# A change to a kernel

A Trainium2 kernel in Tile for eight cores. Each change is traced through the code before it is run; then its result is given, and at the end why.

## The inputs

From the reference program:

~~~python
kernel_name = 'mk_seq_postln_d1_jaxref_r8_f984d6'
_drawn_inputs = setup_float32
def setup_float32(seed: int=0):
    np.random.seed(seed)
    _w = jnp.asarray
    def _L0_attn_setup():
        import jax, jax.numpy as jnp
        import numpy as np
        B, T, C = (2, 256, 128)
        NH = 16
        HD = C // NH
        def build_alibi_bias(n_head, max_len):
            slopes = jnp.arange(1, n_head + 1, dtype=jnp.float32) / n_head
            ar = jnp.arange(max_len, dtype=jnp.float32)
            return slopes[:, None, None] * (ar[None, None, :] - ar[None, :, None])
        key = jax.random.key(0)
        ks = jax.random.split(key, 7)
        s = 0.02
        return {'x': jax.random.normal(ks[0], (B, T, C), dtype=jnp.float32), 'q_w': jax.random.normal(ks[1], (C, C), dtype=jnp.float32) * s, 'q_b': jnp.zeros((C,), dtype=jnp.float32), 'kv_w': jax.random.normal(ks[2], (C, 2 * C), dtype=jnp.float32) * s, 'kv_b': jnp.zeros((2 * C,), dtype=jnp.float32), 'o_w': jax.random.normal(ks[3], (C, C), dtype=jnp.float32) * s, 'o_b': jnp.zeros((C,), dtype=jnp.float32)}
    _L0_attn_in = _L0_attn_setup()
    def _L0_ffn_setup():
        import jax, jax.numpy as jnp
        import numpy as np
        TOP_K = 2
        def _ffn(x, gw, uw, dw):
            return jax.nn.silu(x @ gw.T) * (x @ uw.T) @ dw.T
        key = jax.random.key(0)
        ks = jax.random.split(key, 8)
        w = lambda k, shape: jax.random.normal(k, shape, jnp.float32) * 0.02
        return dict(x=jax.random.normal(ks[0], (4, 256, 128), jnp.float32), gate_w=w(ks[1], (8, 128)), expert_gate=w(ks[2], (8, 352, 128)), expert_up=w(ks[3], (8, 352, 128)), expert_down=w(ks[4], (8, 128, 352)), shared_gate=w(ks[5], (352, 128)), shared_up=w(ks[6], (352, 128)), shared_down=w(ks[7], (128, 352)))
    _L0_ffn_in = _L0_ffn_setup()
    _d = {'L0_attn_x': _L0_attn_in['x'], 'L0_attn_q_w': _L0_attn_in['q_w'], 'L0_attn_q_b': _L0_attn_in['q_b'], 'L0_attn_kv_w': _L0_attn_in['kv_w'], 'L0_attn_kv_b': _L0_attn_in['kv_b'], 'L0_attn_o_w': _L0_attn_in['o_w'], 'L0_attn_o_b': _L0_attn_in['o_b'], 'L0_ffn_gate_w': _L0_ffn_in['gate_w'], 'L0_ffn_expert_gate': _L0_ffn_in['expert_gate'], 'L0_ffn_expert_up': _L0_ffn_in['expert_up'], 'L0_ffn_expert_down': _L0_ffn_in['expert_down'], 'L0_ffn_shared_gate': _L0_ffn_in['shared_gate'], 'L0_ffn_shared_up': _L0_ffn_in['shared_up'], 'L0_ffn_shared_down': _L0_ffn_in['shared_down']}
    _x0 = _d['L0_attn_x']
    _d['L0_attn_x'] = jax.random.normal(jax.random.fold_in(jax.random.key(0), 1), (16, 512, 128), dtype=_x0.dtype)
    del _x0
    return _d
def setup_float32(seed=0):
    import zlib
    import numpy as np
    out = dict(_drawn_inputs(seed))
    spreads = {'L0_attn_q_b': (0.0, 0.8), 'L0_attn_kv_b': (0.0, 0.351), 'L0_attn_o_b': (0.0, 0.1)}
    factors = {'L0_attn_q_w': 8.0,
     'L0_ffn_gate_w': 8.0,
     'L0_ffn_expert_gate': 8.0,
     'L0_ffn_expert_up': 8.0,
     'L0_ffn_expert_down': 8.0,
     'L0_ffn_shared_gate': 5.908,
     'L0_ffn_shared_up': 5.853,
     'L0_ffn_shared_down': 5.877}
    for name, (base, spread) in spreads.items():
        noise = np.random.default_rng([zlib.crc32(name.encode()), seed]).standard_normal(out[name].shape)
        drawn = base * np.exp(spread * noise) if base else spread * noise
        out[name] = jnp.asarray(drawn.astype(out[name].dtype))
    for name, factor in factors.items():
        out[name] = (out[name] * factor).astype(out[name].dtype)
    return out
def setup_inputs():
    return {k: jnp.asarray(v).astype(jnp.bfloat16) for k, v in setup_float32(0).items()}
~~~

## The kernel

This version passes the check below. Lines that stand in the diff are not repeated here, as marked.

~~~python
import ml_dtypes
import numpy as np
from concourse import mybir
F32 = mybir.dt.float32
BF16 = mybir.dt.bfloat16
ACT = mybir.ActivationFunctionType
ALU = mybir.AluOpType
AX = mybir.AxisListType
from concourse.kernels.custom_comms.operand import get_peer_info
from concourse.libnrt import PhysicalAddress, logical_to_physical_core_id
C = 128
NH = 16
HD = 8
# ... lines 14 to 21 stand in the diff
def peer(arm, src, dst):
# ... lines 23 to 58 stand in the diff
        tc.psum_pool(name="psum", bufs=1) as pp,
    ):
        def mm(shape, dt, name):
            return pp.tile(shape, dt, name=name, tag="mm", bufs=3)
# ... lines 63 to 99 stand in the diff
        dn = cp.tile([128, 9, HID], BF16, name="dn")
        for t, sh, ex in (
            (gn, "L0_ffn_shared_gate", "L0_ffn_expert_gate"),
            (un, "L0_ffn_shared_up", "L0_ffn_expert_up"),
        ):
# ... lines 105 to 194 stand in the diff
                    accs[k][:, i % 2, h, 0:9],
                    p_ap,
                    vp[:, 4 * b + j, h, :],
                    start=first[k],
                    stop=(j == i),
                    skip_group_check=True,
                )
                first[k] = False
            for half in range(4):
                prs = pairs[2 * half : 2 * half + 2]
# ... lines 205 to 241 stand in the diff
                nc.vector.tensor_tensor(
                    ytok[:, 4 * b + 2 * k : 4 * b + 2 * k + 2, :].rearrange("p t (h d) -> p t h d", d=8),
                    accs[k][:, :, :, 0:8],
# ... lines 245 to 250 stand in the diff
            ve = wp.tile([128, 4], F32, name="ve", tag="ve", bufs=2)
            rs = wp.tile([128, 4], F32, name="rs", tag="rs", bufs=2)
            for t in range(4):
                nc.vector.bn_stats(st[:, t, :], z[:, t, :])
                nc.vector.bn_aggr(mv[:, t, :], st[:, t, :])
            nc.gpsimd.tensor_scalar(ve[:], mv[:, :, 1], 1e-5, None, ALU.add)
# ... lines 257 to 281 stand in the diff
                    pl[:, t, 0:E], x1T32[:, 512 * b + 128 * t : 512 * b + 128 * t + 128], gwt[:], start=True, stop=True
                )
            lg = wp.tile([128, 4, E], F32, name="lg", tag="lg", bufs=2)
            nc.vector.tensor_copy(lg[:], pl[:, :, 0:E])
            m8 = wp.tile([128, 4, 8], F32, name="m8", tag="m8", bufs=2)
            for t in range(4):
# ... lines 288 to 297 stand in the diff
            sm = wp.tile([128, 4, 1], F32, name="sm", tag="sm", bufs=2)
            nc.vector.tensor_reduce(sa[:], ex[:], AX.X, ALU.add)
            nc.vector.tensor_reduce(sm[:], em[:], AX.X, ALU.add)
            dn_ = wp.tile([128, 4, 1], F32, name="dn_", tag="dn_", bufs=2)
            nc.vector.scalar_tensor_tensor(dn_[:], sa[:], 1e-20, sm[:], ALU.mult, ALU.add)
# ... lines 303 to 323 stand in the diff
        def weights():
# ... lines 325 to 344 stand in the diff
                for t, (h0, hn) in enumerate(HT):
# ... lines 346 to 357 stand in the diff
                            h[:hn, 128 * i : 128 * i + 128],
                            dT[:hn, e, t, :],
                            start=(e == 0 and t == 0 and i == 0),
# ... lines 361 to 371 stand in the diff
            for arm in tc.SwitchCoreId([mybir.EngineType.Pool]):
                rank = arm.logical % 8
                base = arm.logical - rank
                if rank == 0:
                    total = 0
                    for r in range(1, 8):
                        total += bin(peer(arm, base + r, arm).peer_dma_mask).count("1")
                    cc.wait_entry_barrier(synchronizes=[every[:]])
# ... lines 380 to 398 stand in the diff
~~~

## The check

Each version is built for the chip and then run in the instruction-level simulator with its race detector on. The run must end, and the outputs must be finite and agree with the reference within bounds. A version can fail by a data race, a semaphore race, a deadlock, NaN or inf, wrong values, a read of memory that it has not written, or a refusal by the build. The simulator fills memory that was never written with NaN and refuses most reads of bytes that still belong to an earlier tile. Tile gives a tile its slot at its first write; tiles of one tag take their slots in the order in which the code first writes them, while other ready work may be reordered; a deadlock over slots is found when the kernel is built.

## Change 1, to the kernel above

~~~diff
--- before.py
+++ after.py
@@ -14,8 +14,10 @@
 E = 8
 HID = 352
 HT = [(0, 128), (128, 128), (256, 96)]
-KR = 28
+KR = 29
 SCALE = float(1.0 / np.sqrt(8.0))
+CAP = 64
+BOUND = 54.0
 RB = ("core_a", "core_b", "hbm")
 def input_shard_spec():
     return {"L0_attn_x": (RB, None, None)}
@@ -23,36 +25,43 @@
     def pa(a):
         return a.pa if hasattr(a, "pa") else PhysicalAddress.from_phys(logical_to_physical_core_id(a, arm.node_id_4), node_id=arm.node_id_4)
     return get_peer_info(pa(src), pa(dst))
-def _aug_tables():
+def _tables():
     pos = np.arange(512)
-    a, b, c = pos // 256, (pos // 16) % 16, pos % 16
-    qa = np.zeros((128, 4, 512), np.float32)
-    ka = np.zeros((128, 512), np.float32)
-    for j in range(4):
-        r = 32 * j + 8
-        ka[r] = 256 * a
-        ka[r + 1] = 16 * b + c
-        ka[r + 2 : r + 5] = 1.0
+    rt = np.zeros((20, 512), np.float32)
+    rt[0:2] = 1.0
+    rt[2], rt[3], rt[4] = pos // 256, (pos // 16) % 16, pos % 16
+    for s in range(1, 16):
+        rt[4 + s] = pos // 32 < s
+    lq = np.zeros((20, 4, 4, 32), np.float32)
+    lk = np.zeros((20, 4, 4, 32), np.float32)
+    for h in range(16):
+        q, k = lq[:, h // 4, h % 4], lk[:, h // 4, h % 4]
+        q[1, 8:10] = (h + 1) / 16.0
+        q[2, 10], q[3, 11], q[4, 12] = -16.0 * (h + 1), -1.0 * (h + 1), -(h + 1) / 16.0
+        k[2, 8], k[3, 9], k[4, 9] = 256.0, 16.0, 1.0
+        k[1, 10:13] = 1.0
+        k[1, 28] = 1.0
         for s in range(1, 16):
-            ka[r + 4 + s] = pos // 32 == s
-            qa[r + 4 + s] = -30000.0 * (pos // 32 < s)
-        for g in range(4):
-            h = 4 * g + j + 1
-            qa[r, g] = h / 16.0
-            qa[r + 1, g] = h / 16.0
-            qa[r + 2, g] = -16.0 * h * a
-            qa[r + 3, g] = -1.0 * h * b
-            qa[r + 4, g] = -h * c / 16.0
-    return qa.astype(ml_dtypes.bfloat16), ka.astype(ml_dtypes.bfloat16)
+            q[4 + s, 12 + s] = -30000.0
+            k[4 + s, 12 + s] = -1.0
+            k[5 + s if s < 15 else 1, 12 + s] = 1.0
+    return rt, lq.reshape(20, 512), lk.reshape(20, 512)
 def kernel(tc, ins, outs):
     nc = tc.nc
     x = ins["L0_attn_x"]
     out = outs[0]
-    qa_np, ka_np = _aug_tables()
-    qa_d = nc.inline_tensor(qa_np, name="qa_tab")
-    ka_d = nc.inline_tensor(ka_np, name="ka_tab")
-    id_d = nc.inline_tensor(np.eye(128).astype(ml_dtypes.bfloat16), name="id_tab")
-    id32_d = nc.inline_tensor(np.eye(128, dtype=np.float32), name="id32_tab")
+    bf = lambda a: np.ascontiguousarray(a).astype(ml_dtypes.bfloat16)
+    rt_np, lq_np, lk_np = _tables()
+    ar = np.arange(128)
+    upper = ar[:, None] > ar[None, :]
+    consts = np.concatenate(
+        [np.eye(128), ar[:, None] < ar[None, :], np.tile(np.arange(1, CAP + 1), (128, 1))], axis=1
+    )
+    c16_d = nc.inline_tensor(bf(consts), name="c16_tab")
+    rl_d = nc.inline_tensor(bf(np.stack([rt_np, lq_np, lk_np], axis=1)), name="rl_tab")
+    c32_np = np.concatenate([np.eye(128), ar[:, None] // 8 == np.arange(16)[None]], axis=1)
+    c32_d = nc.inline_tensor(c32_np.astype(np.float32), name="c32_tab")
+    cm_d = nc.inline_tensor(bf(np.stack([-1e30 * upper, -1e30 * upper.T], axis=1)), name="cm_tab")
     with (
         tc.sbuf_pool(name="const", bufs=1) as cp,
         tc.sbuf_pool(name="work", bufs=1) as wp,
@@ -63,37 +72,35 @@
         def acc(shape, name):
             return pp.tile(shape, F32, name=name, tag="acc", bufs=2)
         xtok = cp.tile([128, 8, C], BF16, name="xtok")
-        xv = x.rearrange("b (t p) c -> p b t c", p=128)
-        ident = cp.tile([128, 128], BF16, name="ident")
-        nc.sync.dma_start(out=xtok[:, 0:4, :], in_=xv[:, 0])
-        nc.scalar.dma_start(out=ident[:], in_=id_d[:, :])
+        xv = x.rearrange("b (p t) c -> b p (t c)", t=4)
+        nc.sync.dma_start(out=xtok[:, 0:4, :].rearrange("p t c -> p (t c)"), in_=xv[0])
+        c16 = cp.tile([128, 256 + CAP], BF16, name="c16")
+        nc.scalar.dma_start(out=c16[:], in_=c16_d[:, :])
+        ident, tri, iota = c16[:, 0:128], c16[:, 128:256], c16[:, 256 : 256 + CAP]
+        rl = cp.tile([128, 3, 512], BF16, name="rl")
+        nc.vector.memset(rl[:], 0.0)
         qw = cp.tile([C, C], BF16, name="qw")
         kvw = cp.tile([C, 2 * C], BF16, name="kvw")
-        nc.scalar.dma_start(out=qw[:], in_=ins["L0_attn_q_w"][:, :])
-        nc.sync.dma_start(out=kvw[:], in_=ins["L0_attn_kv_w"][:, :])
-        qa = cp.tile([128, 4, 512], BF16, name="qa")
-        ka = cp.tile([128, 512], BF16, name="ka")
-        nc.scalar.dma_start(out=ka[:], in_=ka_d[:, :])
-        nc.sync.dma_start(out=qa[:], in_=qa_d[:, :, :])
-        nc.sync.dma_start(out=xtok[:, 4:8, :], in_=xv[:, 1])
-        bq = cp.tile([128, 4], BF16, name="bq")
-        bk = cp.tile([128, 4], BF16, name="bk")
-        nc.gpsimd.memset(bq[:], 0.0)
-        nc.gpsimd.memset(bk[:], 0.0)
-        qbv = ins["L0_attn_q_b"].rearrange("(g j d) -> j d g", g=4, j=4)
-        kbv = ins["L0_attn_kv_b"][0:C].rearrange("(g j d) -> j d g", g=4, j=4)
-        for j in range(4):
-            nc.gpsimd.dma_start(out=bq[32 * j : 32 * j + 8, :], in_=qbv[j])
-            nc.gpsimd.dma_start(out=bk[32 * j : 32 * j + 8, :], in_=kbv[j])
+        nc.sync.dma_start(out=qw[:], in_=ins["L0_attn_q_w"][:, :])
+        nc.scalar.dma_start(out=kvw[:], in_=ins["L0_attn_kv_w"][:, :])
+        brow = cp.tile([1, 2, C], BF16, name="brow")
+        nc.sync.dma_start(out=brow[:, 0, :], in_=ins["L0_attn_q_b"][:].unsqueeze(0))
+        nc.scalar.dma_start(out=brow[:, 1, :], in_=ins["L0_attn_kv_b"][0:C].unsqueeze(0))
+        nc.sync.dma_start(out=rl[0:20], in_=rl_d[:, :, :])
+        nc.sync.dma_start(out=xtok[:, 4:8, :].rearrange("p t c -> p (t c)"), in_=xv[1])
+        bp = cp.tile([128, 2], BF16, name="bp")
+        c32 = cp.tile([128, 144], F32, name="c32")
         bv = cp.tile([128, C], BF16, name="bv")
         ob = cp.tile([128, C], BF16, name="ob")
+        nc.gpsimd.dma_start(out=bp[:, 0:1], in_=ins["L0_attn_q_b"][:].unsqueeze(1))
+        nc.gpsimd.dma_start(out=bp[:, 1:2], in_=ins["L0_attn_kv_b"][0:C].unsqueeze(1))
+        nc.gpsimd.dma_start(out=c32[:], in_=c32_d[:, :])
         nc.gpsimd.dma_start(out=bv[:], in_=ins["L0_attn_kv_b"][C : 2 * C].unsqueeze(0).to_broadcast([128, C]))
         nc.gpsimd.dma_start(out=ob[:], in_=ins["L0_attn_o_b"][:].unsqueeze(0).to_broadcast([128, C]))
+        ident32, headones = c32[:, 0:128], c32[:, 128:144]
         ow = cp.tile([C, C], BF16, name="ow")
+        gwn = cp.tile([E, C], BF16, name="gwn")
         nc.gpsimd.dma_start(out=ow[:], in_=ins["L0_attn_o_w"][:, :])
-        ident32 = cp.tile([128, 128], F32, name="ident32")
-        nc.gpsimd.dma_start(out=ident32[:], in_=id32_d[:, :])
-        gwn = cp.tile([E, C], BF16, name="gwn")
         nc.gpsimd.dma_start(out=gwn[:], in_=ins["L0_ffn_gate_w"][:, :])
         gn = cp.tile([128, 9, 3, C], BF16, name="gn")
         un = cp.tile([128, 9, 3, C], BF16, name="un")
@@ -105,90 +112,125 @@
             nc.sync.dma_start(out=t[:, 0, 0:2, :], in_=ins[sh][0:256, :].rearrange("(t p) c -> p t c", p=128))
             nc.sync.dma_start(out=t[:96, 0, 2, :], in_=ins[sh][256:352, :])
             for e0 in (0, 4):
-                nc.sync.dma_start(
-                    out=t[:, 1 + e0 : 5 + e0, 0, :],
-                    in_=ins[ex][e0 : e0 + 4, 0:128, :].rearrange("e p c -> p e c"),
-                )
-                nc.sync.dma_start(
-                    out=t[:, 1 + e0 : 5 + e0, 1, :],
-                    in_=ins[ex][e0 : e0 + 4, 128:256, :].rearrange("e p c -> p e c"),
-                )
-                nc.sync.dma_start(
-                    out=t[:96, 1 + e0 : 5 + e0, 2, :],
-                    in_=ins[ex][e0 : e0 + 4, 256:352, :].rearrange("e p c -> p e c"),
-                )
+                for k, (h0, hn) in enumerate(HT):
+                    nc.sync.dma_start(
+                        out=t[:hn, 1 + e0 : 5 + e0, k, :],
+                        in_=ins[ex][e0 : e0 + 4, h0 : h0 + hn, :].rearrange("e p c -> p e c"),
+                    )
         nc.sync.dma_start(out=dn[:, 0, :], in_=ins["L0_ffn_shared_down"][:, :])
         nc.sync.dma_start(out=dn[:, 1:9, :], in_=ins["L0_ffn_expert_down"].rearrange("e c h -> c e h"))
         wqe = cp.tile([C, 4, 4, 32], BF16, name="wqe")
         wke = cp.tile([C, 4, 4, 32], BF16, name="wke")
         nc.vector.memset(wqe[:], 0.0)
         nc.vector.memset(wke[:], 0.0)
-        nc.vector.tensor_copy(wqe[:, :, :, 0:8], qw[:].rearrange("c (g j d) -> c g j d", g=4, j=4))
-        nc.vector.tensor_copy(wke[:, :, :, 0:8], kvw[:, 0:C].rearrange("c (g j d) -> c g j d", g=4, j=4))
-        bqs = cp.tile([128, 4], F32, name="bqs")
-        bkf = cp.tile([128, 4], F32, name="bkf")
-        nc.gpsimd.tensor_scalar_mul(bqs[:], bq[:], SCALE)
-        nc.gpsimd.tensor_copy(bkf[:], bk[:])
-        augq = cp.tile([128, 4, 512], F32, name="augq")
-        augk = cp.tile([128, 4, 512], F32, name="augk")
-        for g in range(4):
-            nc.scalar.activation(augk[:, g, :], ka[:], ACT.Identity, bias=bkf[:, g : g + 1])
-            nc.gpsimd.tensor_scalar(augq[:, g, :], qa[:, g, :], bqs[:, g : g + 1], None, ALU.add)
-        xb = cp.tile([128, 8, C], F32, name="xb")
+        ones = cp.tile([128, 128], F32, name="ones")
+        nc.gpsimd.memset(ones[:], 1.0)
+        nhalf = cp.tile([128, 4], F32, name="nhalf")
+        nc.gpsimd.memset(nhalf[:], -0.5)
         vp = cp.tile([128, 8, NH, 9], BF16, name="vp")
         nc.gpsimd.memset(vp[:, :, :, 8:9], 1.0)
+        nc.vector.tensor_scalar(
+            wqe[:, :, :, 0:8], qw[:].rearrange("c (g j d) -> c g j d", g=4, j=4), SCALE, None, ALU.mult
+        )
+        nc.vector.tensor_copy(wke[:, :, :, 0:8], kvw[:, 0:C].rearrange("c (g j d) -> c g j d", g=4, j=4))
+        for n, sc in ((0, SCALE), (1, 1.0)):
+            nc.vector.tensor_scalar(
+                rl[0:1, 1 + n, :].rearrange("o (h r) -> o h r", r=32)[:, :, 0:8],
+                brow[:, n, :].rearrange("o (h d) -> o h d", d=8),
+                sc,
+                None,
+                ALU.mult,
+            )
+        xb = cp.tile([128, 8, C], F32, name="xb")
         gwt = cp.tile([C, E], F32, name="gwt")
-        nhalf = cp.tile([128, 4], F32, name="nhalf")
-        nc.gpsimd.memset(nhalf[:], -0.5)
+        every = cp.tile([128, 8, 8 * C], BF16, name="every")
         xT = cp.tile([C, 1024], BF16, name="xT")
-        qT = cp.tile([128, 2, 4, 512], BF16, name="qT")
-        kT = cp.tile([128, 2, 4, 512], BF16, name="kT")
-        for b in range(2):
+        qk = cp.tile([128, 2, 4, 2, 512], BF16, name="qk")
+        bad = cp.tile([128, 4], F32, name="bad")
+        safe = cp.tile([128, 2], F32, name="safe")
+        def project(b):
             pt = mm([128, 2048], BF16, "pt")
             for t in range(4):
-                nc.tensor.transpose(pt[:, 128 * t : 128 * t + 128], xtok[:, 4 * b + t, :], ident[:])
-            nc.vector.tensor_copy(xT[:, 512 * b : 512 * b + 512], pt[:, 0:512])
+                nc.tensor.transpose(pt[:, 128 * t : 128 * t + 128], xtok[:, 4 * b + t, :], ident)
+            nc.vector.tensor_copy(
+                xT[:, 512 * b : 512 * b + 512].rearrange("c (p t) -> c t p", t=4),
+                pt[:, 0:512].rearrange("c (t p) -> c t p", t=4),
+            )
             xs = xT[:, 512 * b : 512 * b + 512]
-            for g in range(4):
+            def group(g):
                 pq = mm([128, 2, 512], F32, "pq")
-                nc.tensor.matmul(pq[:, 0, :], wqe[:, g].rearrange("c j r -> c (j r)"), xs, start=True, stop=True)
-                nc.tensor.matmul(pq[:, 1, :], wke[:, g].rearrange("c j r -> c (j r)"), xs, start=True, stop=True)
-                nc.vector.scalar_tensor_tensor(qT[:, b, g, :], pq[:, 0, :], SCALE, augq[:, g, :], ALU.mult, ALU.add)
-                nc.vector.tensor_tensor(kT[:, b, g, :], pq[:, 1, :], augk[:, g, :], ALU.add)
-                if g == 0:
-                    pv = mm([128, 4, 256], F32, "pv")
-                    for t in range(4):
-                        nc.tensor.matmul(pv[:, t, 0:128], xs[:, 128 * t : 128 * t + 128], kvw[:, C : 2 * C], start=True, stop=True)
-                    nc.vector.tensor_tensor(
-                        vp[:, 4 * b : 4 * b + 4, :, 0:8],
-                        pv[:, :, 0:128].rearrange("p t (h d) -> p t h d", d=8),
-                        bv[:].rearrange("p (h d) -> p h d", d=8).unsqueeze(1).to_broadcast([128, 4, NH, 8]),
-                        ALU.add,
-                    )
+                for n, w in ((0, wqe), (1, wke)):
+                    nc.tensor.matmul(pq[:, n, :], w[:, g].rearrange("c j r -> c (j r)"), xs, start=True, stop=False)
+                    nc.tensor.matmul(pq[:, n, :], rl[:, 1 + n, 128 * g : 128 * g + 128], rl[:, 0, :], start=False, stop=True)
+                if b == 0 and g != 2:
+                    nc.scalar.copy(qk[:, b, g], pq[:])
+                else:
+                    nc.vector.tensor_copy(qk[:, b, g], pq[:])
+            pc = mm([128, 2, 512], F32, "pc")
+            nc.tensor.matmul(pc[:, 0, :], qw[:], xs, start=True, stop=True)
+            nc.tensor.matmul(pc[:, 1, :], kvw[:, 0:C], xs, start=True, stop=True)
+            m2 = wp.tile([128, 2], F32, name="m2", tag="m2", bufs=2)
+            nc.vector.tensor_reduce(m2[:], pc[:], AX.X, ALU.max, apply_absolute_value=True)
+            ba = wp.tile([128, 2], F32, name="ba", tag="ba", bufs=2)
+            nc.vector.tensor_scalar(ba[:], bp[:], 0.0, None, ALU.abs_max)
+            nc.vector.tensor_tensor(m2[:], m2[:], ba[:], ALU.add)
+            pr = wp.tile([128, 1], F32, name="pr", tag="pr", bufs=2)
+            nc.vector.scalar_tensor_tensor(pr[:], m2[:, 0:1], SCALE, m2[:, 1:2], ALU.mult, ALU.mult)
+            yield
+            group(0)
+            yield
+            pb = mm([128, 512], F32, "pb")
+            nc.tensor.matmul(pb[:, 0:16], pr[:].to_broadcast([128, 128]), headones, start=True, stop=True)
+            bm = wp.tile([128, 1], F32, name="bm", tag="bm", bufs=2)
+            nc.vector.tensor_reduce(bm[:], pb[:, 0:16], AX.X, ALU.max)
+            nc.vector.tensor_scalar(safe[:, b : b + 1], bm[:], BOUND, None, ALU.is_lt)
+            nc.vector.tensor_scalar(bad[:, b : b + 1], safe[:, b : b + 1], -1.0, 1.0, ALU.mult, ALU.add)
+            group(1)
+            yield
+            pv = mm([128, 4, 256], F32, "pv")
+            for t in range(4):
+                nc.tensor.matmul(pv[:, t, 0:128], xs[:, 128 * t : 128 * t + 128], kvw[:, C : 2 * C], start=True, stop=True)
+            nc.vector.tensor_tensor(
+                vp[:, 4 * b : 4 * b + 4, :, 0:8],
+                pv[:, :, 0:128].rearrange("p t (h d) -> p t h d", d=8),
+                bv[:].rearrange("p (h d) -> p h d", d=8).unsqueeze(1).to_broadcast([128, 4, NH, 8]),
+                ALU.add,
+            )
             nc.gpsimd.tensor_tensor(
                 xb[:, 4 * b : 4 * b + 4, :], xtok[:, 4 * b : 4 * b + 4, :], ob[:].unsqueeze(1).to_broadcast([128, 4, C]), ALU.add
             )
+            yield
+            group(2)
+            yield
+            group(3)
+            yield
         x1 = cp.tile([128, 8, C], F32, name="x1")
+        x1b = cp.tile([128, 8, C], BF16, name="x1b")
         x1T = cp.tile([C, 1024], BF16, name="x1T")
         x1T32 = cp.tile([C, 1024], F32, name="x1T32")
         ytok = cp.tile([128, 8, C], BF16, name="ytok")
         pairs = [(0, 1), (4, 5), (8, 9), (12, 13), (2, 3), (6, 7), (10, 11), (14, 15)]
-        def smm(ps_ap, b, h, j, q0, q1):
+        cm = cp.tile([128, 2, 128], BF16, name="cm")
+        def smm(ps_ap, b, h, j, q0, q1, exact):
             g, r = h // 4, 32 * (h % 4)
             nc.tensor.matmul(
                 ps_ap,
-                kT[r : r + KR, b, g, 128 * j : 128 * j + 128],
-                qT[r : r + KR, b, g, q0:q1],
+                qk[r : r + KR, b, g, 1, 128 * j : 128 * j + 128],
+                qk[r : r + KR, b, g, 0, q0:q1],
                 start=True,
-                stop=True,
+                stop=not exact,
+                skip_group_check=exact,
             )
+            if exact:
+                nc.tensor.matmul(ps_ap[:, 0:128], ident, cm[:, 0, :], start=False, stop=True, skip_group_check=True)
         def mask(ap):
             nc.gpsimd.affine_select(
                 out=ap, in_=ap, pattern=[[0, ap.shape[1]], [1, 128]], compare_op=ALU.is_ge, fill=0.0, base=0, channel_multiplier=-1
             )
-        def attention(b):
+        def attention(b, exact=False):
             accs = [acc([128, 2, NH, 16], f"pvacc{k}") for k in range(2)]
             first = [True, True]
+            scale = 1.0 if exact else safe[:, b : b + 1]
             def pvmm(p_ap, h, j, i):
                 k = i // 2
                 nc.tensor.matmul(
@@ -205,37 +247,40 @@
                 for pr in prs:
                     s = mm([128, 2, 512], F32, "s_a")
                     for n, h in enumerate(pr):
-                        smm(s[:, n, :], b, h, 0, 0, 512)
+                        smm(s[:, n, :], b, h, 0, 0, 512, exact)
                     p = wp.tile([128, 2, 512], BF16, name="p_a", tag="p", bufs=6)
-                    nc.scalar.activation(p[:], s[:], ACT.Exp)
+                    nc.scalar.activation(p[:], s[:], ACT.Exp, scale=scale)
                     mask(p[:, :, 0:128])
                     for n, h in enumerate(pr):
                         for i in range(4):
                             pvmm(p[:, n, 128 * i : 128 * i + 128], h, 0, i)
+                    yield
                     s = mm([128, 2, 512], F32, "s_b")
                     for n, h in enumerate(pr):
-                        smm(s[:, n, 0:384], b, h, 1, 128, 512)
-                        smm(s[:, n, 384:512], b, h, 3, 384, 512)
+                        smm(s[:, n, 0:384], b, h, 1, 128, 512, exact)
+                        smm(s[:, n, 384:512], b, h, 3, 384, 512, exact)
                     p = wp.tile([128, 2, 512], BF16, name="p_b", tag="p", bufs=6)
-                    nc.scalar.activation(p[:], s[:], ACT.Exp)
+                    nc.scalar.activation(p[:], s[:], ACT.Exp, scale=scale)
                     mask(p[:, :, 0:128])
                     mask(p[:, :, 384:512])
                     for n, h in enumerate(pr):
                         for i in range(1, 4):
                             pvmm(p[:, n, 128 * (i - 1) : 128 * i], h, 1, i)
                         pvmm(p[:, n, 384:512], h, 3, 3)
+                    yield
                 s = mm([128, 2, 2, 256], F32, "s_c")
                 for n in range(2):
                     for m, pr in enumerate(prs):
-                        smm(s[:, n, m, :], b, pr[n], 2, 256, 512)
+                        smm(s[:, n, m, :], b, pr[n], 2, 256, 512, exact)
                 p = wp.tile([128, 2, 2, 256], BF16, name="p_c", tag="p", bufs=6)
-                nc.scalar.activation(p[:], s[:], ACT.Exp)
+                nc.scalar.activation(p[:], s[:], ACT.Exp, scale=scale)
                 pm = p[:].rearrange("p n m q -> p (n m) q")
                 mask(pm[:, :, 0:128])
                 for n in range(2):
                     for m, pr in enumerate(prs):
                         for i in (2, 3):
                             pvmm(p[:, n, m, 128 * (i - 2) : 128 * (i - 1)], pr[n], 2, i)
+                yield
             for k in range(2):
                 rc = wp.tile([128, 2, NH, 1], F32, name="rc", tag="rc", bufs=2)
                 nc.vector.reciprocal(rc[:], accs[k][:, :, :, 8:9])
@@ -245,6 +290,31 @@
                     rc[:].to_broadcast([128, 2, NH, 8]),
                     ALU.mult,
                 )
+        def rowmax(b):
+            for i in range(4):
+                n = 128 * (i + 1)
+                for g in range(4):
+                    mt = wp.tile([128, 128], BF16, name="mt", tag="mt", bufs=2)
+                    nc.vector.memset(mt[:], 0.0)
+                    for j in range(4):
+                        r = 32 * j
+                        ps = mm([128, 512], F32, "ps_max")
+                        nc.tensor.matmul(
+                            ps[:, 0:n],
+                            qk[r : r + KR, b, g, 0, n - 128 : n],
+                            qk[r : r + KR, b, g, 1, 0:n],
+                            start=True,
+                            stop=False,
+                            skip_group_check=True,
+                        )
+                        nc.tensor.matmul(ps[:, n - 128 : n], ident, cm[:, 1, :], start=False, stop=True, skip_group_check=True)
+                        rm = wp.tile([128, 1], F32, name="rm", tag="rm", bufs=2)
+                        nc.vector.tensor_reduce(rm[:], ps[:, 0:n], AX.X, ALU.max)
+                        nc.vector.tensor_scalar(mt[:, r + 28 : r + 29], rm[:], -1.0, None, ALU.mult)
+                    pt = mm([128, 2048], BF16, "pt_max")
+                    nc.tensor.transpose(pt[:, 0:128], mt[:], ident)
+                    dst = qk[:, b, g, 0, n - 128 : n]
+                    nc.vector.tensor_tensor(dst, dst, pt[:, 0:128], ALU.add)
         def layernorm(z, dst, t0):
             st = wp.tile([128, 4, 6], F32, name="st", tag="st", bufs=2)
             mv = wp.tile([128, 4, 2], F32, name="mv", tag="mv", bufs=2)
@@ -257,25 +327,35 @@
             nc.gpsimd.tensor_tensor(rs[:], ve[:], nhalf[:], ALU.pow)
             for t in range(4):
                 nc.vector.tensor_scalar(dst[:, t0 + t, :], z[:, t, :], mv[:, t, 0:1], rs[:, t : t + 1], ALU.subtract, ALU.mult)
-        xe = cp.tile([C, 9, 1024], BF16, name="xe")
-        def post(b):
+        xe = cp.tile([C, 9, 512], BF16, name="xe")
+        S = cp.tile([128, 2, 4, E, CAP], BF16, name="S")
+        Sw = cp.tile([128, 2, E, 4, CAP], BF16, name="Sw")
+        xg = cp.tile([C, 2, E, 4, CAP], BF16, name="xg")
+        SwT = cp.tile([128, 2, 2, E, 128], BF16, name="SwT")
+        def post(b, exact=False):
             pt = mm([128, 2048], BF16, "pty")
             for t in range(4):
-                nc.tensor.transpose(pt[:, 128 * t : 128 * t + 128], ytok[:, 4 * b + t, :], ident[:])
+                nc.tensor.transpose(pt[:, 128 * t : 128 * t + 128], ytok[:, 4 * b + t, :], ident)
             yT = wp.tile([C, 512], BF16, name="yT", tag="yT", bufs=2)
             nc.vector.tensor_copy(yT[:], pt[:, 0:512])
+            yv = yT[:].rearrange("c (p t) -> c t p", t=4)
+            yield
             po = mm([128, 2, 512], F32, "po")
             for t in range(4):
-                nc.tensor.matmul(po[:, 0, 128 * t : 128 * t + 128], yT[:, 128 * t : 128 * t + 128], ow[:], start=True, stop=True)
+                nc.tensor.matmul(po[:, 0, 128 * t : 128 * t + 128], yv[:, t, :], ow[:], start=True, stop=True)
             z = wp.tile([128, 4, C], F32, name="z", tag="z", bufs=2)
             nc.vector.tensor_tensor(z[:], po[:, 0, :].rearrange("p (t c) -> p t c", c=C), xb[:, 4 * b : 4 * b + 4, :], ALU.add)
             layernorm(z, x1, 4 * b)
+            if not exact:
+                nc.gpsimd.tensor_copy(x1b[:, 4 * b : 4 * b + 4, :], x1[:, 4 * b : 4 * b + 4, :])
+            yield
             pt1 = mm([128, 1024], F32, "pt1")
             for t in range(4):
-                nc.tensor.transpose(pt1[:, 128 * t : 128 * t + 128], x1[:, 4 * b + t, :], ident32[:])
+                nc.tensor.transpose(pt1[:, 128 * t : 128 * t + 128], x1[:, 4 * b + t, :], ident32)
             sl = slice(512 * b, 512 * b + 512)
+            nc.vector.tensor_copy(x1T32[:, sl], pt1[:, 0:512])
             nc.vector.tensor_copy(x1T[:, sl], pt1[:, 0:512])
-            nc.vector.tensor_copy(x1T32[:, sl], pt1[:, 0:512])
+            yield
             pl = mm([128, 4, 256], F32, "pl")
             for t in range(4):
                 nc.tensor.matmul(
@@ -288,10 +368,27 @@
                 nc.vector.max(m8[:, t, :], lg[:, t, :])
             d = wp.tile([128, 4, E], F32, name="d", tag="d", bufs=2)
             nc.vector.tensor_tensor(d[:], lg[:], m8[:, :, 0:1].to_broadcast([128, 4, E]), ALU.subtract)
-            msk = wp.tile([128, 4, E], F32, name="msk", tag="msk", bufs=2)
+            msk = wp.tile([128, 4, E], BF16, name="msk", tag="msk", bufs=2)
             nc.vector.tensor_tensor(msk[:], lg[:], m8[:, :, 1:2].to_broadcast([128, 4, E]), ALU.is_ge)
             ex = wp.tile([128, 4, E], F32, name="ex", tag="ex", bufs=2)
             nc.scalar.activation(ex[:], d[:], ACT.Exp)
+            yield
+            if not exact:
+                pos = mm([128, 4, E], F32, "pos")
+                nc.tensor.matmul(
+                    pos[:].rearrange("p t e -> p (t e)"), tri, msk[:].rearrange("p t e -> p (t e)"), start=True, stop=True
+                )
+                q1 = wp.tile([128, 4, E, 1], BF16, name="q1", tag="q1", bufs=2)
+                nc.vector.scalar_tensor_tensor(q1[:, :, :, 0], pos[:], 1.0, msk[:], ALU.add, ALU.mult)
+                for t2 in range(2):
+                    nc.vector.tensor_tensor(
+                        S[:, b, 2 * t2 : 2 * t2 + 2],
+                        iota.unsqueeze(1).unsqueeze(1).to_broadcast([128, 2, E, CAP]),
+                        q1[:, 2 * t2 : 2 * t2 + 2].to_broadcast([128, 2, E, CAP]),
+                        ALU.is_equal,
+                    )
+                nc.vector.tensor_scalar(q1[:, :, :, 0], q1[:, :, :, 0], CAP + 0.5, None, ALU.is_gt)
+                nc.vector.tensor_reduce(bad[:, 2 + b : 3 + b], q1[:, :, :, 0], AX.XY, ALU.add)
             em = wp.tile([128, 4, E], F32, name="em", tag="em", bufs=2)
             nc.vector.tensor_tensor(em[:], ex[:], msk[:], ALU.mult)
             sa = wp.tile([128, 4, 1], F32, name="sa", tag="sa", bufs=2)
@@ -303,21 +400,54 @@
             nc.vector.reciprocal(dn_[:], dn_[:])
             w = wp.tile([128, 4, E], BF16, name="w", tag="w", bufs=2)
             nc.vector.tensor_tensor(w[:], em[:], dn_[:].to_broadcast([128, 4, E]), ALU.mult)
-            for e2 in range(4):
-                pw = mm([128, 2, 512], F32, "pw")
-                for n in range(2):
-                    e = 2 * e2 + n
-                    for t in range(4):
+            yield
+            if not exact:
+                for t in range(4):
+                    nc.gpsimd.tensor_tensor(
+                        Sw[:, b, :, t, :], S[:, b, t], w[:, t, :].unsqueeze(2).to_broadcast([128, E, CAP]), ALU.mult
+                    )
+                for t2 in range(2):
+                    px = mm([128, 2, 512], F32, "px")
+                    for n in range(2):
+                        t = 2 * t2 + n
                         nc.tensor.matmul(
-                            pw[:, n, 128 * t : 128 * t + 128],
-                            w[:, t, e : e + 1].to_broadcast([128, 128]),
-                            ident[:],
-                            start=True,
-                            stop=True,
+                            px[:, n, :], x1b[:, 4 * b + t, :], S[:, b, t].rearrange("p e s -> p (e s)"), start=True, stop=True
                         )
-                nc.vector.tensor_tensor(
-                    xe[:, 1 + 2 * e2 : 3 + 2 * e2, sl], pw[:], x1T[:, sl].unsqueeze(1).to_broadcast([128, 2, 512]), ALU.mult
-                )
+                    nc.scalar.copy(
+                        xg[:, b, :, 2 * t2 : 2 * t2 + 2, :].rearrange("c e t s -> c t e s"),
+                        px[:].rearrange("c t (e s) -> c t e s", s=CAP),
+                    )
+                    yield
+                for e4 in range(2):
+                    ps = mm([128, 4, 2, 256], BF16, "psw")
+                    for n in range(4):
+                        e = 4 * e4 + n
+                        for t2 in range(2):
+                            nc.tensor.transpose(
+                                ps[:, n, t2, 0:128],
+                                Sw[:, b, e, 2 * t2 : 2 * t2 + 2, :].rearrange("p t s -> p (t s)"),
+                                ident,
+                            )
+                    nc.vector.tensor_copy(
+                        SwT[:, b, :, 4 * e4 : 4 * e4 + 4, :].rearrange("p t e q -> p e t q"), ps[:, :, :, 0:128]
+                    )
+                    yield
+            else:
+                for e2 in range(4):
+                    pw = mm([128, 2, 512], F32, "pw")
+                    for n in range(2):
+                        e = 2 * e2 + n
+                        for t in range(4):
+                            nc.tensor.matmul(
+                                pw[:, n, 128 * t : 128 * t + 128],
+                                w[:, t, e : e + 1].to_broadcast([128, 128]),
+                                ident,
+                                start=True,
+                                stop=True,
+                            )
+                    nc.vector.tensor_tensor(
+                        xe[:, 1 + 2 * e2 : 3 + 2 * e2, :], pw[:], x1T[:, sl].unsqueeze(1).to_broadcast([128, 2, 512]), ALU.mult
+                    )
         gT = cp.tile([C, 9, HID], BF16, name="gT")
         uT = cp.tile([C, 9, HID], BF16, name="uT")
         dT = cp.tile([128, 9, 3, C], BF16, name="dT")
@@ -325,20 +455,40 @@
             pg = mm([128, 2048], BF16, "pgw")
             nc.tensor.transpose(pg[:, 0:E], gwn[:], ident[0:E, 0:E])
             nc.vector.tensor_copy(gwt[:], pg[:, 0:E])
-            k = 0
+            yield
             for e in range(9):
                 for n, dst in ((gn, gT), (un, uT)):
                     pt = mm([128, 2048], BF16, "ptw")
                     for t, (h0, hn) in enumerate(HT):
                         nc.tensor.transpose(pt[:, h0 : h0 + hn], n[:hn, e, t, :], ident[:hn, :hn])
                     nc.vector.tensor_copy(dst[:, e, :], pt[:, 0:HID])
+                yield
                 pt = mm([128, 2048], BF16, "ptw")
                 for t, (h0, hn) in enumerate(HT):
-                    nc.tensor.transpose(pt[:hn, 128 * t : 128 * t + 128], dn[:, e, h0 : h0 + hn], ident[:])
+                    nc.tensor.transpose(pt[:hn, 128 * t : 128 * t + 128], dn[:, e, h0 : h0 + hn], ident)
                 nc.vector.tensor_copy(dT[:, e, 0:2, :], pt[:, 0:256].rearrange("p (t c) -> p t c", c=C))
                 nc.vector.tensor_copy(dT[:96, e, 2, :], pt[:96, 256:384])
+                yield
+            for k in range(4):
+                nc.gpsimd.memset(every[:, 2 * k : 2 * k + 2, :], 0.0)
+                yield
         fin = cp.tile([128, 8, C], BF16, name="fin")
-        def ffn(b):
+        good = cp.tile([128, 1], F32, name="good")
+        def gate_up(units, hn, width):
+            gu = mm([128, 2, 512], F32, "gu")
+            for n, (wg, wu, rhs) in enumerate(units):
+                nc.tensor.matmul(gu[:hn, 0, width * n : width * (n + 1)], wg, rhs, start=True, stop=True)
+            for n, (wg, wu, rhs) in enumerate(units):
+                r2 = rhs[1] if isinstance(rhs, tuple) else rhs
+                nc.tensor.matmul(gu[:hn, 1, width * n : width * (n + 1)], wu, r2, start=True, stop=True)
+            return gu
+        def act_mul(gu, hn, name, bufs):
+            sg = wp.tile([128, 512], BF16, name="sg", tag="sg", bufs=3)
+            nc.scalar.activation(sg[:hn], gu[:hn, 0, :], ACT.Silu)
+            h = wp.tile([128, 512], BF16, name=name, tag=name, bufs=bufs)
+            nc.vector.tensor_tensor(h[:hn], sg[:hn], gu[:hn, 1, :], ALU.mult)
+            return h
+        def ffn_dense(b):
             sl = slice(512 * b, 512 * b + 512)
             a = acc([128, 4, C], "ffnacc")
             for e in range(9):
@@ -346,12 +496,9 @@
                     gu = mm([128, 2, 512], F32, "gu")
                     nc.tensor.matmul(gu[:hn, 0, :], gT[:, e, h0 : h0 + hn], x1T[:, sl], start=True, stop=True)
                     nc.tensor.matmul(
-                        gu[:hn, 1, :], uT[:, e, h0 : h0 + hn], x1T[:, sl] if e == 0 else xe[:, e, sl], start=True, stop=True
-                    )
-                    sg = wp.tile([128, 512], BF16, name="sg", tag="sg", bufs=3)
-                    nc.scalar.activation(sg[:hn], gu[:hn, 0, :], ACT.Silu)
-                    h = wp.tile([128, 512], BF16, name="h", tag="h", bufs=3)
-                    nc.vector.tensor_tensor(h[:hn], sg[:hn], gu[:hn, 1, :], ALU.mult)
+                        gu[:hn, 1, :], uT[:, e, h0 : h0 + hn], x1T[:, sl] if e == 0 else xe[:, e, :], start=True, stop=True
+                    )
+                    h = act_mul(gu, hn, "h", 4)
                     for i in range(4):
                         nc.tensor.matmul(
                             a[:, i, :],
@@ -361,11 +508,73 @@
                             stop=(e == 8 and t == 2),
                             skip_group_check=True,
                         )
+            xv1 = x1[:, 4 * b : 4 * b + 4, :]
+            nc.vector.tensor_tensor(xv1, a[:], xv1, ALU.add)
+        def ffn(b):
+            sl = slice(512 * b, 512 * b + 512)
+            hs = []
+            for t, (h0, hn) in enumerate(HT):
+                gu = gate_up([(gT[:, 0, h0 : h0 + hn], uT[:, 0, h0 : h0 + hn], x1T[:, sl])], hn, 512)
+                hs.append(act_mul(gu, hn, "hs", 3))
+            ysb = wp.tile([128, E, 2, C], BF16, name="ysb", tag="ysb", bufs=2)
+            for e2 in range(4):
+                h01 = []
+                xs = [xg[:, b, 2 * e2 + n].rearrange("c t s -> c (t s)") for n in range(2)]
+                for n in range(2):
+                    e = 1 + 2 * e2 + n
+                    gu = gate_up(
+                        [(gT[:, e, 128 * t : 128 * t + 128], uT[:, e, 128 * t : 128 * t + 128], xs[n]) for t in range(2)], 128, 256
+                    )
+                    h01.append(act_mul(gu, 128, "h", 4))
+                gu = gate_up([(gT[:, 1 + 2 * e2 + n, 256:352], uT[:, 1 + 2 * e2 + n, 256:352], xs[n]) for n in range(2)], 96, 256)
+                h2 = act_mul(gu, 96, "h2", 2)
+                y = acc([128, 2, 2, C], "y")
+                for n in range(2):
+                    e = 1 + 2 * e2 + n
+                    for p in range(2):
+                        for t, (h0, hn) in enumerate(HT):
+                            lhs = h2[:hn, 256 * n + 128 * p :][:, 0:128] if t == 2 else h01[n][:, 256 * t + 128 * p :][:, 0:128]
+                            nc.tensor.matmul(
+                                y[:, n, p, :],
+                                lhs,
+                                dT[:hn, e, t, :],
+                                start=(n == 0 and p == 0 and t == 0),
+                                stop=(t == 2),
+                                skip_group_check=True,
+                            )
+                nc.vector.tensor_copy(ysb[:, 2 * e2 : 2 * e2 + 2], y[:])
+            a = mm([128, 2, 512], F32, "a2")
+            for t, (h0, hn) in enumerate(HT):
+                for i in range(4):
+                    nc.tensor.matmul(
+                        a[:, i % 2, 128 * (i // 2) : 128 * (i // 2) + 128],
+                        hs[t][:hn, 128 * i : 128 * i + 128],
+                        dT[:hn, 0, t, :],
+                        start=(t == 0 and i < 2),
+                        stop=False,
+                        skip_group_check=True,
+                    )
+            for e in range(E):
+                for i in range(4):
+                    r = 64 * (i % 2)
+                    nc.tensor.matmul(
+                        a[:, i % 2, 128 * (i // 2) : 128 * (i // 2) + 128],
+                        SwT[r : r + 64, b, i // 2, e, :],
+                        ysb[r : r + 64, e, i // 2, :],
+                        start=False,
+                        stop=(e == E - 1),
+                        skip_group_check=True,
+                    )
             z = wp.tile([128, 4, C], F32, name="z2", tag="z", bufs=2)
-            nc.vector.tensor_tensor(z[:], a[:], x1[:, 4 * b : 4 * b + 4, :], ALU.add)
+            nc.vector.scalar_tensor_tensor(
+                z[:].rearrange("p (k n) c -> p n k c", n=2),
+                a[:, :, 0:256].rearrange("p n (k c) -> p n k c", c=C),
+                good[:],
+                x1[:, 4 * b : 4 * b + 4, :].rearrange("p (k n) c -> p n k c", n=2),
+                ALU.mult,
+                ALU.add,
+            )
             layernorm(z, fin, 4 * b)
-        every = cp.tile([128, 8, 8 * C], BF16, name="every")
-        nc.gpsimd.memset(every[:], 0.0)
         def send(cc, sem, b):
             sl = slice(4 * C * b, 4 * C * b + 4 * C)
             src = fin[:].rearrange("p t c -> p (t c)")[:, sl]
@@ -380,19 +589,59 @@
                     cc.wait_inc(sem, total, acquire=[every[:]])
                 else:
                     info = peer(arm, arm, base)
-                    cc.remote_dma(every[:, rank, sl], src, remote_sem=sem, pid=info.peer_pid, routing_id=info.peer_routing_id, dma_engine_mask=info.peer_dma_mask)
-        attention(0)
-        attention(1)
-        weights()
-        post(0)
-        post(1)
+                    cc.remote_dma(
+                        every[:, rank, sl],
+                        src,
+                        remote_sem=sem,
+                        pid=info.peer_pid,
+                        routing_id=info.peer_routing_id,
+                        dma_engine_mask=info.peer_dma_mask,
+                    )
+        def run(gen):
+            for _ in gen:
+                pass
+        def interleave(main, fill):
+            for _ in main:
+                next(fill, None)
+            return fill
+        def chain(*gens):
+            for g in gens:
+                yield from g
+        p0 = project(0)
+        run(p0)
+        wgen = weights()
+        fill = chain(project(1), wgen)
+        interleave(attention(0), fill)
+        fill = chain(fill, post(0))
+        interleave(attention(1), fill)
+        run(fill)
+        run(post(1))
+        pf = mm([128, 512], F32, "pf")
+        nc.tensor.matmul(pf[:, 0:4], ones[:], bad[:], start=True, stop=True)
+        nbad = cp.tile([128, 1], F32, name="nbad")
+        nc.vector.tensor_reduce(nbad[:], pf[:, 0:4], AX.X, ALU.add)
+        nc.vector.tensor_scalar(good[:], nbad[:], 0.5, None, ALU.is_lt)
+        flag = cp.tile([1, 1], mybir.dt.int32, name="flag")
+        nc.vector.tensor_scalar(flag[:], nbad[0:1, :], 0.5, None, ALU.is_gt)
+        _, (flag_rv,) = nc.values_load_multi_w_load_instructions(flag[:], min_val=0, max_val=1)
+        with tc.If(flag_rv > 0):
+            nc.sync.dma_start(out=cm[:], in_=cm_d[:, :, :])
+            for b in range(2):
+                rowmax(b)
+                run(attention(b, True))
+                run(post(b, True))
+                ffn_dense(b)
         ffn(0)
         ffn(1)
-        ov = out.rearrange("(r b) (t p) c -> p r b t c", r=8, p=128)
+        ov = out.rearrange("(r b) (p t) c -> p r b (t c)", r=8, t=4)
+        ev = every[:].rearrange("p r (b f) -> p r b f", b=2)
         for b in range(2):
-            nc.scalar.dma_start(out=ov[:, 0, b], in_=fin[:, 4 * b : 4 * b + 4, :])
+            nc.scalar.dma_start(out=ov[:, 0, b], in_=fin[:, 4 * b : 4 * b + 4, :].rearrange("p t c -> p (t c)"))
         with tc.collective(replica_groups=[list(range(8))], shared_outs=[every[:]], sems=2) as cc:
             send(cc, cc.sems[0], 0)
             send(cc, cc.sems[1], 1)
-        for r in range(1, 8):
-            nc.sync.dma_start(out=ov[:, r].rearrange("p b t c -> p (b t) c"), in_=every[:, r, :].rearrange("p (t c) -> p t c", c=C))
+        for b in range(2):
+            for k, r in enumerate((1, 3, 5, 7)):
+                r1 = min(r + 2, 8)
+                eng = nc.sync if k % 2 == 0 else nc.scalar
+                eng.dma_start(out=ov[:, r:r1, b], in_=ev[:, r:r1, b])
~~~

### Trace

1. Hunks in order.
- KR 28→29, CAP, BOUND; `_tables` gives rt/lq/lk (20 rows).
- Inline tables c16, rl, c32, cm.
- Token order becomes `(p t)`; loads of rl, brow, bp, c32.
- wqe scaled; bias written into rl; `project` is a generator writing qk, safe, bad, vp through mm tiles, and xb.
- `smm`/`attention` gain exact and scale; `rowmax` is new.
- `post` gains the gather (S, Sw, xg, SwT).
- `weights` yields; `every` is cleared in four pieces.
- `ffn_dense` beside a slot-based `ffn`; tags h, hs, h2, ysb; y on tag acc, a2 on tag mm.
- The tail: interleaving, flag, `tc.If`, regrouped output DMAs.

2. Tables. For head h, `q[1, 8:10]` with `rt[1]=1` gives (h+1)/16 in rows 8 and 9; k row 8 = 256a, row 9 = 16b+c. Rows 10 to 12 of q are -16(h+1)a, -(h+1)b, -(h+1)c/16 against 1. The sum is (h+1)/16·(kpos-qpos), as before. For s=1, q row 13 is -30000·(qblk<1); k row 13 is -(blk<1)+(blk<2), which is blk==1. For s=15, the last term is `rt[1]`, giving 1-(blk<15). The last row index is 4+15=19, inside 20. Row 28 of q is 0, of k is 1, so KR=29 adds 0 until rowmax. The highest row read is 96+29=125 <128. Matches.

3. Who fills rl? `nc.vector.memset(rl[:], 0.0)` covers all 128 partitions, the DMA fills rows 0:20, and `tensor_scalar(rl[0:1, 1 + n, :]...)` puts the biases in row 0, columns 0:8 of each 32, where `rt[0]=1`. The K=128 matmul reads only written bytes. SCALE now sits in wqe and the q bias, so q is scaled once; `group` copies without scaling. An extra bf16 rounding of the weights is the only difference.

4. Token order. xtok[p,t] is token 4p+t; transposed column 128t+p goes through `"c (p t) -> c t p"` to xT column 4p+t, so xT is in sequence order. V uses `xs[:, 128t...]`, natural, and so is ytok. `yv[:, t, :]` picks tokens 4p+t for po, matching xb, x1, fin and `ov = ...(p t) c`. Closed consistently at the output.

5. Does exp without a maximum overflow? `pr` per channel is SCALE·max|q|·max|k|, with bias maxima added. headones sums eight channels per head; the broadcast lhsT puts the sums on every partition. Under 54, a causal score is at most 54. Inside an anticausal 32-block the alibi adds at most 31, so exp(85)≈8e36 is finite in fp32 and bf16, then `affine_select` fills 0. The diagonal term is at least exp(-54), so the reciprocal is finite. With q standard deviation near 1.8 and k near 0.23, typical maxima 7.5 and 1.2 give about 8·7.5·1.2·0.354≈25, below 54. An unsafe batch gets scale 0, and finite data.

6. PSUM and row tiles in attention. mm has three slots of 4 KiB (six banks), acc two of 2 KiB: eight banks. Pair (0,1) writes rows 0 and 32 to banks n=0 and 1; s_c puts heads 0 and 4, both row 0, in bank 0. One row tile per bank holds. pq opens and closes each bank's group before the next.

7. Gather. `tri[k,m]=k<m`, so pos counts earlier selected tokens and q1=(pos+1)·msk, at most 128, exact in bf16. S marks slot s where iota 1..64 equals q1; unselected 0 never matches. About 32 of 128 tokens pick an expert, far from 64; otherwise `is_gt 64.5` raises bad. px is x1bᵀS, [C, (e s)], and xg is written in the matching permuted view. Unused slots are zero columns: silu(0)·0=0. All of xg is written over t2=0,1.

8. SwT. Transposing Sw's (t s) 128 columns gives row 64·(t%2)+s; psw is bf16 like its input, 4096 bytes. The copy orders (e,t,q) on both sides. All of t2 and e4 are covered.

9. ffn slots. gu with width 256 holds t=0,1 of one expert, so `h01[n][:, 256 * t + 128 * p :]` is right; the 96-row part holds n=0,1, so `256 * n + 128 * p` is right. y starts only at n=p=t=0, one bank; later column ranges find clear bits and overwrite, as the Trainium skill's PSUM page says for groups at disjoint columns. a2: `start=(t == 0 and i < 2)` clears banks 0 and 1 once; i=2,3 overwrite their clear columns.

10. Do the K=64 matmuls of a2 collide? The PSUM page makes writes at the same time from different row tiles of one tiling mode into one bank and 32-partition quadrant an error. No bank ever sees both row tiles. The earlier hs matmuls use K=128 or 96, which occupy both halves' rows, so they are not independent row tiles. ysb rows 64(i%2)+s at `i // 2` match y's p chunk. z's view `(k n)` equals t=2k+n. One PSUM input, scalar `good` in SBUF.

11. Generators. attention yields 4·(2·2+1)=20 times. project(1) yields 6, leaving 14 of weights' 23 during attention(0); the remaining 9 and post(0)'s 9 make 18 <20. Thus project(1) is traced before attention(1), and gwt (weights' first yield) before post(0). attention(0)'s division is traced before its generator ends, ahead of post(0).

12. Slot deadlock? No mm tile stays unread across a yield: s, pq, pv, px and psw each have their reader before it. pos is first written after msk, which needs only pl. pvacc tiles of b=1 wait for the divisions of b=0, traced earlier. hs uses three of three, released by a2(0), which precedes gu of ffn(1) in mm order. h has two live of four; y alternates on acc. No held slot waits on a later one.

13. The branch. bad's four columns are written by project(0/1) and post(0/1). `ones`ᵀ·bad sums them; flag is 0 for these inputs. cm is written inside the If before use, and only there is it read. xe likewise. With flag 0, good=1 and x1 is untouched. How the register load is synchronised is the helper's affair; its lines are not printed.

14. Space: const about 151,100 bytes; work: p 12,288, sg/h/hs/h2 12,288, ysb 8,192, z and yT 6,144, small tiles under 4 KiB; about 193,000 of some 212,900 usable. Fits.

15. Output. `every` is fully cleared by four memsets before `wait_entry_barrier(synchronizes=[every[:]])`. r ranges 1:3, 3:5, 5:7, 7:8 cover 1..7 for both b; ov and ev slices are both [128, n, 512].

16. Weighing: no certain fault emerged. Residual risks are rounding that flips a router choice, and the builder's handling of the If. The riskiest access is the K=64 accumulation into a2, closed by `a[:, i % 2, ...]` paired with `r = 64 * (i % 2)`. The forecast is a pass.

Verdict before the run: it passes the check (chance of passing: 77 in 100).

### Result

The version was refused by the build.

~~~text
AssertionError: scalar_tensor_tensor: in1 lowers to [[1024, 128], [128, 2], [256, 2], [1, 128]], which has 3 free dimensions of more than one element; the compiler back end takes at most two besides the partition dimension (contiguous dimensions merge: slice or rearrange the operand so that they do, or issue one scalar_tensor_tensor per outer index) (the compiler back end: "ScalarTensorTensor instruction requires 2D or 3D inputs")
~~~

## Why change 1 failed

Another version passed the same check. Against the failing version:

~~~diff
--- before.py
+++ after.py
@@ -172,7 +172,7 @@
             m2 = wp.tile([128, 2], F32, name="m2", tag="m2", bufs=2)
             nc.vector.tensor_reduce(m2[:], pc[:], AX.X, ALU.max, apply_absolute_value=True)
             ba = wp.tile([128, 2], F32, name="ba", tag="ba", bufs=2)
-            nc.vector.tensor_scalar(ba[:], bp[:], 0.0, None, ALU.abs_max)
+            nc.vector.tensor_reduce(ba[:], bp[:].unsqueeze(2), AX.X, ALU.max, apply_absolute_value=True)
             nc.vector.tensor_tensor(m2[:], m2[:], ba[:], ALU.add)
             pr = wp.tile([128, 1], F32, name="pr", tag="pr", bufs=2)
             nc.vector.scalar_tensor_tensor(pr[:], m2[:, 0:1], SCALE, m2[:, 1:2], ALU.mult, ALU.mult)
@@ -566,14 +566,11 @@
                         skip_group_check=True,
                     )
             z = wp.tile([128, 4, C], F32, name="z2", tag="z", bufs=2)
-            nc.vector.scalar_tensor_tensor(
-                z[:].rearrange("p (k n) c -> p n k c", n=2),
-                a[:, :, 0:256].rearrange("p n (k c) -> p n k c", c=C),
-                good[:],
-                x1[:, 4 * b : 4 * b + 4, :].rearrange("p (k n) c -> p n k c", n=2),
-                ALU.mult,
-                ALU.add,
-            )
+            zv = z[:].rearrange("p (k n) c -> p n k c", n=2)
+            xv1 = x1[:, 4 * b : 4 * b + 4, :].rearrange("p (k n) c -> p n k c", n=2)
+            av = a[:, :, 0:256].rearrange("p n (k c) -> p n k c", c=C)
+            for n in range(2):
+                nc.vector.scalar_tensor_tensor(zv[:, n], av[:, n], good[:], xv1[:, n], ALU.mult, ALU.add)
             layernorm(z, fin, 4 * b)
         def send(cc, sem, b):
             sl = slice(4 * C * b, 4 * C * b + 4 * C)
~~~

The refusal concerns the final combine in `ffn`: `nc.vector.scalar_tensor_tensor(` with in1 `x1[:, 4 * b : 4 * b + 4, :].rearrange("p (k n) c -> p n k c", n=2)`.

A row of x1 has 8·128 = 1024 elements. Token tile t = 2k+n starts at 128t, so n steps 128, k steps 256 and c steps 1. The order n, k, c gives `[[1024, 128], [128, 2], [256, 2], [1, 128]]`.

Nothing merges. n over k would need a step of 512, and k over c a step of 128. Three free dimensions remain, where the message allows two; the rule comes from the message. The output view of z has the same three. In0 does not: in `a[:, :, 0:256]`, k steps 128 over c's 128, so they merge and leave [512, 2], [1, 256].

The second hunk, with `for n in range(2):` and `zv[:, n], av[:, n], good[:], xv1[:, n]`, fixes n. The operands then keep [256, 2], [1, 128], or one run of 256 for in0. The same elements are computed by two instructions, so this cures the refusal. The first hunk replaces `ALU.abs_max` by a `tensor_reduce` over absolute values; the message does not concern that line, and nothing printed shows whether the replacement was needed.

On a chip. The build refuses this version, so no program exists and nothing reaches a chip.

The trace in hindsight. Step 10 reached the very instruction and stopped short: "z's view `(k n)` equals t=2k+n. One PSUM input, scalar `good` in SBUF." It checked the index mapping, the memories and the scalar, but assumed that any rearranged view is a legal operand. The steps were never written out.

Doing so from `x1 = cp.tile([128, 8, C], F32, name="x1")` and `"p (k n) c -> p n k c"` gives 128, 256, 1 at once: a swapped pair that cannot merge. The limit itself had to be known for this instruction. It does not follow from `tensor_copy`, whose output `SwT[:, b, :, 4 * e4 : 4 * e4 + 4, :].rearrange("p t e q -> p e t q")` keeps three free dimensions, [128, 4], [1024, 2], [1, 128], and stands unchanged in the repaired version that passed.

Step 16's "no certain fault emerged" rests on that omission. Two smaller slips play no part in the refusal. In step 2 the number 125 is the end of the slice, and the last row read is 124. In step 3 the rounding of the weights is not the only difference, because the scaled q bias is now rounded to bf16 in `rl` too, where `bqs` and `augq` kept it in fp32. The recounts of steps 11 and 14 (20, 6, 23 and 9 yields; const about 151,100 bytes) hold.

To carry over. When a change gives `scalar_tensor_tensor` a rearranged view, write each operand's steps and counts, merge contiguous dimensions, and check that at most two free dimensions remain; swapping the halves of a split axis, as `(k n)` to `n k`, prevents merging.
